# A change to a kernel

A Trainium2 kernel in raw Bass. Each change is traced through the code before it is run; then its result is given, and at the end why.

## The inputs

From the reference program:

~~~python
kernel_name = 'mk_conv_preact_d1_conv_nhwc128_r4_3df941'
_drawn_inputs = setup_inputs
def setup_inputs(seed: int=0):
    np.random.seed(seed)
    _w = jnp.asarray
    def _rec_inputs():
        import jax
        import jax.numpy as jnp
        _gk = jax.random.key(seed)
        x = -0.0003957 + 1 * jax.random.normal(jax.random.fold_in(_gk, 1), (32, 56, 56, 32), jnp.float32)
        return x
    x = _rec_inputs()
    def _L0_conv_setup():
        import jax, jax.numpy as jnp
        import numpy as np
        M_FILTERS = 5
        key = jax.random.key(seed)
        ks = jax.random.split(key, 5)
        X = jax.random.normal(ks[0], (32, 56, 56, 32), dtype=jnp.float32)
        W = jax.random.normal(ks[1], (3, 3, 32, 32), dtype=jnp.float32) * 0.1
        beta = jax.random.normal(ks[2], (3,), dtype=jnp.float32)
        v = jax.random.normal(ks[3], (3,), dtype=jnp.float32) * 0.1
        bias = jax.random.normal(ks[4], (3,), dtype=jnp.float32) * 0.1
        return {'X': X, 'W': W, 'beta': beta, 'v': v, 'bias': bias, 'stride': 1}
    _L0_conv_all = _L0_conv_setup()
    _L0_conv_in = {k: v for k, v in _L0_conv_all.items() if k in ('W', 'beta', 'v', 'bias')}
    del _L0_conv_all
    return {'x': x, 'L0_conv_W': _L0_conv_in['W'], 'L0_conv_beta': _L0_conv_in['beta'], 'L0_conv_v': _L0_conv_in['v'], 'L0_conv_bias': _L0_conv_in['bias']}
def setup_inputs(seed=0):
    import zlib
    import numpy as np
    out = dict(_drawn_inputs(seed))
    spreads = {}
    factors = {'L0_conv_bias': 34.0}
    for name, (base, spread) in spreads.items():
        noise = np.random.default_rng([zlib.crc32(name.encode()), seed]).standard_normal(out[name].shape)
        drawn = base * np.exp(spread * noise) if base else spread * noise
        out[name] = jnp.asarray(drawn.astype(out[name].dtype))
    for name, factor in factors.items():
        out[name] = (out[name] * factor).astype(out[name].dtype)
    return out
~~~

## The kernel

This version passes the check below. Parts that the changes do not touch are left out, as marked.

~~~python
from contextlib import ExitStack
import concourse.bass as bass
from concourse import mybir
FP32 = mybir.dt.float32
FP16 = mybir.dt.float16
ALU = mybir.AluOpType
ACT = mybir.ActivationFunctionType
AX = mybir.AxisListType
IMAGES, H, W, C = 32, 56, 56, 32
TAPS = 3
N_ACT = 3
M_FIL = 5
PAIRS = IMAGES // 2
ROWS = 2 * H
G = 4
BLOCKS = W // G
POS = BLOCKS * ROWS
HP = H + 2
BANK = 512
HALF_BLOCKS = [range(0, 8), range(8, 14)]
PER_BANK = [4, 3]
LEAD = 4
X_SLOTS, CH_SLOTS, S_SLOTS = 6, 3, 3
WARM = 4
GRID = 2.0 ** 9
LO_SCALE = 2.0 ** 10
W_SCALE = 2.0 ** 10
ROUND = 1.5 * 2.0 ** 23
GN_EPS = 1e-5
GC = C // 2
GP = GC * (M_FIL + 1)
def preact_conv_kernel(nc, x, w, beta, v, bias, out):
    ctx = ExitStack()
    with ctx:
        def sb(name, shape, dt=FP32):
            return ctx.enter_context(nc.sbuf_tensor(name, shape, dt))
        def ps(name, shape):
            return ctx.enter_context(nc.psum_tensor(name, shape, FP32))
        def sem(name):
            return ctx.enter_context(nc.semaphore(name))
# ... lines 41 to 61 left out
        same_ch_row = sb("same_ch_row", [128, C])
        ones = sb("ones", [128, 128])
        eps_col = sb("eps_col", [128, 1])
        params = sb("params", [128, 3, N_ACT])
        beta_bias = sb("beta_bias", [128, N_ACT])
        magn = sb("magn", [128, N_ACT])
        pick = sb("pick", [128, 2, N_ACT])
# ... lines 69 to 73 left out
        filt = sb("filt", [128, TAPS, 2, C, M_FIL + 1])
        gram_prod = sb("gram_prod", [GP, M_FIL + 1, GC])
        w_stat = sb("w_stat", [128, 16])
# ... lines 77 to 81 left out
        gram = sb("gram", [128, M_FIL, M_FIL + 1])
        outer = sb("outer", [128, M_FIL, M_FIL + 1])
        neg_row = sb("neg_row", [128, M_FIL, M_FIL + 1])
        inv = sb("inv", [128, M_FIL])
        size = sb("size", [128, 3])
        w_eff = sb("w_eff", [128, TAPS, 2, C])
        w_mm = sb("w_mm", [128, 3, TAPS, 2, C], FP16)
        w_edge = sb("w_edge", [128, 3, TAPS, 2, C], FP16)
        y_scale = sb("y_scale", [128, 1])
        y_const = sb("y_const", [128, 1])
        x_ps = ps("x_ps", [128, 2, BANK])
        y_ps = ps("y_ps", [128, 2, BANK])
        conv_ps = [ps(f"conv_ps{f}", [128, 2, BANK]) for f in range(2)]
        stat_ps = x_ps[:, 0, 464:464 + 6 * G]
        w_sum_ps = conv_ps[0][:, 0, 0:2]
        gram_ps = conv_ps[0][0:GP, 0, 0:GP]
        solve_ps = conv_ps[0][:, 1, 0:M_FIL * (M_FIL + 1)]
        x_left = [sem(f"x_left{i}") for i in range(X_SLOTS)]
        x_right = [sem(f"x_right{i}") for i in range(X_SLOTS)]
        x_transposed = sem("x_transposed")
        x_copied = sem("x_copied")
        lanes_ready = sem("lanes_ready")
        gathered = sem("gathered")
        moments_ready = sem("moments_ready")
# ... lines 106 to 110 left out
        hi_made, lo_made = sem("hi_made"), sem("lo_made")
# ... lines 112 to 119 left out
        same_ch_ready = sem("same_ch_ready")
# ... lines 121 to 123 left out
        divisor_ready, inverse_ready = sem("divisor_ready"), sem("inverse_ready")
        pool_vec = sem("pool_vec")
        params_loaded = sem("params_loaded")
        bias_loaded = sem("bias_loaded")
        w_loaded = sem("w_loaded")
        consts_ready = sem("consts_ready")
        w_lane_stats = sem("w_lane_stats")
# ... lines 131 to 136 left out
        corners_zero = sem("corners_zero")
        gram_made = sem("gram_made")
        gram_lanes = sem("gram_lanes")
        gram_summed = sem("gram_summed")
        w_ready = sem("w_ready")
        edge_zero, edge_ready = sem("edge_zero"), sem("edge_ready")
        y_scale_ready = sem("y_scale_ready")
# ... lines 144 to 146 left out
        IN_COLS = [slice(0, 32 * C), slice(32 * C, W * C)]
        OUT_COLS = [slice(0, 32 * C), slice(32 * C, W * C)]
        def real(q):
            return 0 <= q < PAIRS
        def half_bank(f):
            return PER_BANK[f] * ROWS
        def load_filter(eng, o):
            eng.dma_start(w_raw[C * o:C * (o + TAPS), :, o, :], w.rearrange("a k i o -> (k i) a o"))\
                .then_inc(w_loaded, 16)
        block = ctx.enter_context(nc.Block())
        @block.sync
        def _(sp):
            def load_x(q, f):
                s = q % X_SLOTS
                loaded = (x_left, x_right)[f][s]
                sp.dma_start(x_nat[s][:, IN_COLS[f]], x_pairs[q][:, IN_COLS[f]]).then_inc(loaded, 16)
                if f == 1:
                    sp.dma_start(x_nat[s][:, W * C:], x_pairs[q][:, 0:C]).then_inc(loaded, 16)
            def store(q, f):
                b = q % 2
                sp.wait_ge(y_added, 2 * q + f + 1)
                if f == 0:
                    sp.dma_start(out_pairs[q][:, C:33 * C], y_nat[b][:, 0:32 * C]).then_inc(y_stored[b], 16)
                else:
                    sp.dma_start(out_pairs[q][:, 33 * C:], y_nat[b][:, 32 * C:55 * C]).then_inc(y_stored[b], 16)
                    sp.dma_start(out_pairs[q][:, 0:C], y_nat[b][:, 55 * C:]).then_inc(y_stored[b], 16)
            def shift(q, part):
                b = q % S_SLOTS
                sp.wait_ge((hi_made, lo_made)[part], q + 1)
                done = (hi_shifted, lo_shifted)[part][b]
                sp.dma_start(s_odd[b][0:64, part], s_even[b][64:128, part]).then_inc(done, 16)
                sp.dma_start(s_odd[b][64:128, part, 0:26], s_even[b][0:64, part, 2:28]).then_inc(done, 16)
                sp.dma_start(s_odd[b][64:128, part, 26:28], s_even[b][0:64, part, 0:2]).then_inc(done, 16)
            load_filter(sp, 0)
            load_x(0, 0)
            load_x(0, 1)
            for q in range(1, X_SLOTS):
                load_x(q, 0)
                load_x(q, 1)
            for p in range(-2, PAIRS):
                if real(p):
                    store(p, 0)
                if real(p + 2):
                    shift(p + 2, 0)
                    shift(p + 2, 1)
                if real(p):
                    store(p, 1)
                    if real(p + X_SLOTS):
                        load_x(p + X_SLOTS, 0)
                        load_x(p + X_SLOTS, 1)
            for b in range(2):
                sp.wait_ge(y_stored[b], 48 * (PAIRS // 2))
        @block.gpsimd
        def _(pool):
# ... lines 201 to 206 left out
            def mark(ins):
                ins.then_inc(pool_vec, 1)
                done["n"] += 1
            def link(ins):
                mark(ins)
                pool.wait_ge(pool_vec, done["n"])
            def order_beta():
                pool.wait_ge(params_loaded, 32)
                mark(nc.gpsimd.tensor_copy(tmp[:, 1, :], params[:, 0, :]))
                mark(ts(tmp[:, 2, :], params[:, 1, :], 0.5, 0.5, ALU.subtract, ALU.mult))
                for n in range(N_ACT):
# ... lines 218 to 229 left out
                link(tt(tmp[:, 7:9, 0:2], src[:, :, 0:1].broadcast_to([128, 2, 2]),
                        pick[:, 0:1, 1:3].broadcast_to([128, 2, 2]), ALU.mult))
                tt(order[:, :, 1:3], tmp[:, 5:7, 0:2], tmp[:, 7:9, 0:2], ALU.add).then_inc(order_ready, 1)
                tt(order[:, :, 0:1], tmp[:, 3:5, 0:1], tmp[:, 3:5, 1:2], ALU.add).then_inc(order_ready, 1)
                pool.wait_ge(order_ready, 2)
                tt(order[:, :, 0:1], order[:, :, 0:1], tmp[:, 3:5, 2:3], ALU.add).then_inc(order_ready, 1)
                pool.wait_ge(order_ready, 3)
            def split_ratios():
# ... lines 238 to 270 left out
            pool.wait_ge(w_signed, M_FIL)
            pool.memset(filt[0:C, :, 1, :, 0:M_FIL], 0.0).then_inc(corners_zero, 1)
            pool.memset(filt[3 * C:4 * C, :, 0, :, 0:M_FIL], 0.0).then_inc(corners_zero, 1)
            pool.wait_ge(corners_zero, 2)
            weigh_low(0)
            pool.wait_ge(lo_weighed, 2)
            pool.wait_ge(w_ready, 3)
            for o in range(2):
                at = slice(64 * o, 64 * (o + 1))
                pool.tensor_copy(w_edge[at, :, :, o, :], w_mm[at, :, :, o, :]).then_inc(edge_ready, 1)
            pool.wait_ge(edge_ready, 2)
            for q in range(1, PAIRS):
                weigh_low(q)
        @block.scalar
        def _(act):
            load_filter(act, 1)
            act.dma_start(params[:, 1, :], v.partition_broadcast(128)).then_inc(params_loaded, 16)
            act.dma_start(params[:, 0, :], beta.partition_broadcast(128)).then_inc(params_loaded, 16)
            act.dma_start(params[:, 2, :], bias.partition_broadcast(128)).then_inc(bias_loaded, 16)
            def copy_in(q, f):
                k = 2 * q + f
                n = half_bank(f)
                at = HALF_BLOCKS[f].start * ROWS
                to = x_ch[q % CH_SLOTS][:].rearrange("p i a h -> p (i a h)")[:, at:at + 2 * n]
                if f == 0 and real(q - CH_SLOTS):
                    act.wait_ge(signed, 6 * (q - CH_SLOTS + 1))
                act.wait_ge(x_transposed, k + 1)
                act.activation(to.rearrange("p (b n) -> p b n", b=2), x_ps[:, :, 0:n],
                               ACT.Copy).then_inc(x_copied, 1)
            def sign(q, n):
                for a in range(2):
                    act.activation(signs[q % 2][:, n, :, a, :], x_ch[q % CH_SLOTS][:, :, a, :], ACT.Sign,
                                   bias=neg_thr[q % 2][:, n, a:a + 1]).then_inc(signed, 1)
            def take_root(q):
                act.wait_ge(moments_ready, 2 * (q + 1))
                act.activation(root[:], moments[q % 2][:, :, 1], ACT.Sqrt, bias=eps_col[:]).then_inc(root_ready, 1)
            def scale_out(p, f):
                k = 2 * p + f
                n = half_bank(f)
                act.wait_ge(conv_done, k + 1)
                if real(p - 1):
                    act.wait_ge(y_transposed, k - 1)
                act.activation(y_ch[f][:].rearrange("p (b n) -> p b n", b=2), conv_ps[f][:, :, 0:n], ACT.Copy,
                               scale=y_scale[:]).then_inc(y_scaled, 1)
            def begin_signs(q):
                act.wait_ge(thr_ready, 3 * (q + 1))
                if real(q - 2):
                    act.wait_ge(hi_made, q - 1)
                    act.wait_ge(lo_weighed, 2 * (q - 1))
                sign(q, 1)
            def sign_filter(m):
                act.wait_ge(w_bias_ready, m + 1)
                act.activation(filt[:, :, :, :, m], w_raw[:], ACT.Sign, bias=w_bias[:, m:m + 1]).then_inc(w_signed, 1)
            def step(p):
                if real(p + 2):
                    sign(p + 2, 2)
                if real(p):
                    scale_out(p, 1)
                if real(p + 2):
                    sign(p + 2, 0)
                if real(p + 3):
                    take_root(p + 3)
                if real(p + LEAD):
                    copy_in(p + LEAD, 0)
                    copy_in(p + LEAD, 1)
                if real(p + 3):
                    begin_signs(p + 3)
                if p == -1:
                    act.wait_ge(y_scale_ready, 1)
                if real(p + 1):
                    scale_out(p + 1, 0)
            act.wait_ge(w_var_ready, 1)
            act.activation(w_stat[:, 5:6], w_stat[:, 4:5], ACT.Sqrt).then_inc(w_root_ready, 1)
            for m in range(3):
                sign_filter(m)
            copy_in(0, 0)
            for m in range(3, M_FIL):
                sign_filter(m)
            copy_in(0, 1)
            act.wait_ge(consts_ready, 1)
            take_root(0)
            copy_in(1, 0)
            copy_in(1, 1)
            begin_signs(0)
            for p in range(-2, PAIRS):
                step(p)
        @block.vector
        def _(dve):
            done = {"n": 0}
            def mark(ins):
                ins.then_inc(vec, 1)
                done["n"] += 1
                return done["n"]
            def settle(n=None):
                dve.wait_ge(vec, done["n"] if n is None else n)
            def link(ins):
                mark(ins)
                settle()
# ... lines 369 to 373 left out
            nc.vector.memset(ones[:], 1.0)
            nc.vector.memset(eps_col[:], GN_EPS).then_inc(consts_ready, 1)
            def masks():
                dve.wait_ge(ident_ready, 1)
                mark(nc.vector.reduce_sum(own_group[:], ident[:].rearrange("p (g c) -> p g c", g=G), axis=AX.X))
                n = mark(nc.vector.reduce_sum(same_ch_row[:], ident[:].rearrange("p (g c) -> p c g", g=G), axis=AX.X))
                col = ident[0:GP, 0:GP].rearrange("p (c m) -> p m c", c=GC)
                mark(nc.vector.reduce_sum(own_filter[:], col[:, 0:M_FIL], axis=AX.X))
                mark(nc.vector.reduce_sum(same_col[:], col.rearrange("p m c -> p c m"), axis=AX.X))
                settle(n)
                nc.vector.tensor_copy(same_ch[:], same_ch_row[:].unsqueeze(1).broadcast_to([128, G, C]))\
                    .then_inc(same_ch_ready, 1)
            def filter_lanes():
                dve.wait_ge(w_loaded, 32)
                link(nc.vector.bn_stats(w_stat[0:96, 6:12], w_raw[0:96, :, 0, :]))
                link(nc.vector.bn_aggr(w_stat[0:96, 0:2], w_stat[0:96, 6:12]))
                link(tt(w_stat[0:96, 2:3], w_stat[0:96, 0:1], w_stat[0:96, 0:1], ALU.mult))
                tt(w_stat[0:96, 1:2], w_stat[0:96, 1:2], w_stat[0:96, 2:3], ALU.add).then_inc(w_lane_stats, 1)
            def filter_var():
                dve.wait_ge(w_summed, 1)
                link(ts(w_stat[:, 12:14], w_sum_ps, 1.0 / 96, None, ALU.mult))
                link(tt(w_stat[:, 3:4], w_stat[:, 12:13], w_stat[:, 12:13], ALU.mult))
                tt(w_stat[:, 4:5], w_stat[:, 13:14], w_stat[:, 3:4], ALU.subtract).then_inc(w_var_ready, 1)
            def filter_bias():
                dve.wait_ge(w_root_ready, 1)
                dve.wait_ge(w_var_ready, 1)
                link(nc.vector.reciprocal(w_stat[:, 14:15], w_stat[:, 5:6]))
                link(tt(w_stat[:, 14:15], w_stat[:, 14:15], w_stat[:, 4:5], ALU.mult))
                link(tt(w_stat[:, 15:16], w_stat[:, 14:15], w_stat[:, 5:6], ALU.add))
                for m in range(M_FIL):
                    u = -1.0 + m * 2.0 / (M_FIL - 1)
                    stt(w_bias[:, m:m + 1], w_stat[:, 15:16], 0.5 * u, w_stat[:, 12:13],
                        ALU.mult, ALU.subtract).then_inc(w_bias_ready, 1)
            def filter_gram():
                dve.wait_ge(gram_made, 1)
                link(tt(gram_prod[:], gram_ps.rearrange("p (c m) -> p m c", c=GC),
                        same_col[:].unsqueeze(1).broadcast_to([GP, M_FIL + 1, GC]), ALU.mult))
                link(nc.vector.reduce_sum(gram_lane[:], gram_prod[:], axis=AX.X))
                tt(gram_spread[:], own_filter[:].unsqueeze(2).broadcast_to([GP, M_FIL, M_FIL + 1]),
                   gram_lane[:].unsqueeze(1).broadcast_to([GP, M_FIL, M_FIL + 1]), ALU.mult).then_inc(gram_lanes, 1)
            def eliminate(m):
                r = M_FIL - 1 - m
                mark(nc.vector.reciprocal(inv[:, m:m + 1], gram[:, m, m:m + 1]))
                if r:
                    mark(tt(outer[:, m + 1:, m + 1:],
                            gram[:, m, m + 1:M_FIL].unsqueeze(2).broadcast_to([128, r, r + 1]),
                            gram[:, m, m + 1:].unsqueeze(1).broadcast_to([128, r, r + 1]), ALU.mult))
                settle()
                if r:
                    mark(stt(gram[:, m + 1:, m + 1:], outer[:, m + 1:, m + 1:], inv[:, m:m + 1],
                             gram[:, m + 1:, m + 1:], ALU.mult, ALU.subtract))
                n = done["n"]
                mark(ts(neg_row[:, m, m + 1:], gram[:, m, m + 1:], inv[:, m:m + 1], -1.0, ALU.mult, ALU.mult))
                settle(n)
            neg_alpha = neg_row[:, :, M_FIL]
            def substitute():
                settle()
                for m in range(M_FIL - 1, 0, -1):
                    link(stt(neg_alpha[:, 0:m], neg_row[:, 0:m, m], neg_alpha[:, m:m + 1], neg_alpha[:, 0:m],
                             ALU.mult, ALU.add))
            def filter_parts():
                neg_w = w_eff[:].rearrange("p a o c -> p (a o c)")
                fl = [filt[:, :, :, :, m].rearrange("p a o c -> p (a o c)") for m in range(M_FIL)]
                dve.wait_ge(corners_zero, 2)
                mark(stt(w_stat[:, 6:11], neg_alpha, -1.0, neg_alpha, ALU.mult, ALU.max))
                link(ts(neg_w, fl[0], neg_alpha[:, 0:1], None, ALU.mult))
                mark(nc.vector.reduce_sum(size[:, 0:1], w_stat[:, 6:11], axis=AX.X))
                link(stt(neg_w, fl[1], neg_alpha[:, 1:2], neg_w, ALU.mult, ALU.add))
                mark(nc.vector.reciprocal(size[:, 1:2], size[:, 0:1]))
                dve.wait_ge(order_ready, 3)
                ts(y_scale[:], size[:, 0:1], order[:, 0, 0:1], 1.0 / W_SCALE, ALU.mult, ALU.mult)\
                    .then_inc(y_scale_ready, 1)
                link(stt(neg_w, fl[2], neg_alpha[:, 2:3], neg_w, ALU.mult, ALU.add))
                mark(ts(size[:, 2:3], size[:, 1:2], -W_SCALE, None, ALU.mult))
                link(stt(neg_w, fl[3], neg_alpha[:, 3:4], neg_w, ALU.mult, ALU.add))
                link(stt(neg_w, fl[4], neg_alpha[:, 4:5], neg_w, ALU.mult, ALU.add))
                wm = [w_mm[:, i].rearrange("p a o c -> p (a o c)") for i in range(3)]
                ts(wm[0], neg_w, size[:, 2:3], None, ALU.mult).then_inc(w_ready, 1)
                dve.wait_ge(w_ready, 1)
                stt(wm[1], neg_w, size[:, 2:3], wm[0], ALU.mult, ALU.subtract).then_inc(w_ready, 1)
                ts(wm[2], wm[0], 1.0 / LO_SCALE, None, ALU.mult).then_inc(w_ready, 1)
                dve.wait_ge(bias_loaded, 16)
                dve.wait_ge(params_loaded, 32)
                mark(tt(beta_bias[:], params[:, 0, :], params[:, 2, :], ALU.mult))
                link(nc.vector.reduce_sum(w_stat[:, 0:1], neg_alpha, axis=AX.X))
                link(nc.vector.reduce_sum(w_stat[:, 1:2], beta_bias[:], axis=AX.X))
                mark(stt(y_const[:], w_stat[:, 0:1], -1.0, w_stat[:, 1:2], ALU.mult, ALU.mult))
            def flat(q, n):
                return signs[q % 2][:, n].rearrange("p i a h -> p (i a h)")
            def rows(t):
                return t[:].rearrange("p (r h) -> p r h", h=H)
            def inner(q, part):
                return s_even[q % S_SLOTS][:, part, :, 1:1 + H]
            def add_x(p, f):
                k = 2 * p + f
                n = PER_BANK[f] * 128
                at = OUT_COLS[f].start
                b = p % 2
                dve.wait_ge(y_transposed, k + 1)
                if f == 0 and real(p - 2):
                    dve.wait_ge(y_stored[b], 48 * (p // 2))
                stt(y_nat[b][:, at:at + 2 * n].rearrange("p (b n) -> p b n", b=2), y_ps[0:ROWS, :, 0:n],
                    y_const[0:ROWS, :],
                    x_nat[p % X_SLOTS][:, C + at:C + at + 2 * n].rearrange("p (b n) -> p b n", b=2),
                    ALU.add, ALU.add).then_inc(y_added, 1)
            def lane_moments(q, f):
                dve.wait_ge(x_copied, 2 * q + f + 1)
                i = HALF_BLOCKS[f]
                for a in range(2):
                    mark(nc.vector.bn_stats(raw_stats[q % 2][:, a, f, :],
                                            x_ch[q % CH_SLOTS][:, i.start:i.stop, a, :]))
            def spread_lanes(q):
                b = q % 2
                settle()
                for a in range(2):
                    mark(nc.vector.bn_aggr(lane_stats[b][:, a, 1:3],
                                           raw_stats[b][:, a].rearrange("p i s -> p (i s)")))
                settle()
                tt(spread_stats[b][:], own_group[:].unsqueeze(2).broadcast_to([128, G, 6]),
                   lane_stats[b][:].rearrange("p a s -> p (a s)").unsqueeze(1).broadcast_to([128, G, 6]),
                   ALU.mult).then_inc(lanes_ready, 1)
            def pair_moments(q):
                dve.wait_ge(gathered, q + 1)
                st = stat_ps.rearrange("p (g a s) -> p g a s", g=G, a=2)
                for a in range(2):
                    nc.vector.bn_aggr(moments[q % 2][:, a, :], st[:, :, a, :]).then_inc(moments_ready, 1)
            def invert_root(q):
                dve.wait_ge(root_ready, q + 1)
                return mark(nc.vector.reciprocal(inv_root[:], root[:]))
            def divide_variance(q, n):
                dve.wait_ge(moments_ready, 2 * (q + 1))
                settle(n)
                return mark(stt(twice_dev[:], moments[q % 2][:, :, 1], GN_EPS, inv_root[:], ALU.add, ALU.mult))
            def add_root(n):
                settle(n)
                return mark(tt(twice_dev[:], twice_dev[:], root[:], ALU.add))
            def make_thresholds(q, n):
                settle(n)
                for m in range(N_ACT):
                    stt(neg_thr[q % 2][:, m, :], twice_dev[:], order[:, 1, m:m + 1], moments[q % 2][:, :, 0],
                        ALU.mult, ALU.subtract).then_inc(thr_ready, 1)
            def thresholds(q):
                make_thresholds(q, add_root(divide_variance(q, invert_root(q))))
            def weigh_high(q):
                dve.wait_ge(signed, 6 * q + 2)
                mark(ts(hi_part[0][:], flat(q, 1), ratio_hi[:, 0:1], None, ALU.mult))
                dve.wait_ge(signed, 6 * q + 4)
                mark(ts(hi_part[1][:], flat(q, 2), ratio_hi[:, 1:2], None, ALU.mult))
            def sum_half(q):
                settle()
                tt(half_hi[:], hi_part[0][:], hi_part[1][:], ALU.add).then_inc(half_made, 1)
            def sum_high(q):
                dve.wait_ge(half_made, q + 1)
                dve.wait_ge(signed, 6 * q + 6)
                if real(q - S_SLOTS):
                    dve.wait_ge(conv_done, 2 * (q - S_SLOTS) + 2)
                tt(inner(q, 0), rows(half_hi), signs[q % 2][:, 0].rearrange("p i a h -> p (i a) h"), ALU.add)\
                    .then_inc(hi_made, 1)
            def sum_low(q):
                dve.wait_ge(lo_weighed, 2 * (q + 1))
                tt(inner(q, 1), rows(lo_part[0]), rows(lo_part[1]), ALU.add).then_inc(lo_made, 1)
            def step(p):
                q, r, t = p + 2, p + 3, p + LEAD
                if real(q):
                    weigh_high(q)
                    sum_half(q)
                if real(p):
                    add_x(p, 0)
                if real(r):
                    pair_moments(r)
                if real(q):
                    sum_high(q)
                if real(r):
                    make_thresholds(r, add_root(divide_variance(r, invert_root(r))))
                if real(p):
                    add_x(p, 1)
                if real(q):
                    sum_low(q)
                if p == -2:
                    filter_parts()
                if real(t):
                    lane_moments(t, 0)
                    lane_moments(t, 1)
                    spread_lanes(t)
            filter_lanes()
            masks()
            filter_var()
            filter_bias()
            lane_moments(0, 0)
            lane_moments(0, 1)
            spread_lanes(0)
            filter_gram()
            pair_moments(0)
            dve.wait_ge(divisor_ready, 1)
            nc.vector.reciprocal(tmp[:, 5, 2:3], tmp[:, 5, 1:2]).then_inc(inverse_ready, 1)
            dve.wait_ge(order_ready, 3)
            thresholds(0)
            dve.wait_ge(gram_summed, 1)
            link(nc.vector.tensor_copy(gram[:], solve_ps.rearrange("p (m n) -> p m n", m=M_FIL)))
            eliminate(0)
            eliminate(1)
            lane_moments(1, 0)
            eliminate(2)
            lane_moments(1, 1)
            spread_lanes(1)
            eliminate(3)
            eliminate(4)
            substitute()
            dve.wait_ge(ratios_ready, 3)
            dve.wait_ge(pads_ready, 2 * S_SLOTS)
            for p in range(-2, PAIRS):
                step(p)
        @block.tensor
        def _(pe):
            def bring_in(q, f):
                k = 2 * q + f
                s = q % X_SLOTS
                if f == 0:
                    pe.wait_ge(x_left[s], 16 * (q // X_SLOTS + 1))
                else:
                    pe.wait_ge(x_right[s], 32 * (q // X_SLOTS + 1))
                if k:
                    pe.wait_ge(x_copied, k)
                for j, i in enumerate(HALF_BLOCKS[f]):
                    at = (j % PER_BANK[f]) * ROWS
                    last = nc.tensor.transpose(x_ps[:, j // PER_BANK[f], at:at + ROWS],
                                               x_nat[s][:, 128 * i:128 * (i + 1)], ident[0:ROWS, 0:ROWS])
                last.then_inc(x_transposed, 1)
            def gather_lanes(q):
                pe.wait_ge(lanes_ready, q + 1)
                if q:
                    pe.wait_ge(moments_ready, 2 * q)
                nc.tensor.matmul(stat_ps, same_ch[:].rearrange("p g c -> p (g c)"),
                                 spread_stats[q % 2][:].rearrange("p g s -> p (g s)"),
                                 start=True, stop=True).then_inc(gathered, 1)
            PRODUCTS = [(0, 0), (0, 1), (1, 2)]
            def convolve(p, f):
                b = p % S_SLOTS
                if f == 0:
                    pe.wait_ge(hi_made, p + 1)
                    pe.wait_ge(hi_shifted[b], 48 * (p // S_SLOTS + 1))
                if real(p - 1):
                    pe.wait_ge(y_scaled, 2 * (p - 1) + f + 1)
                if p == 0 and f == 1:
                    pe.wait_ge(edge_ready, 2)
                for j in range(2):
                    n = PER_BANK[f]
# ... lines 621 to 624 left out
                    for i, (part, kind) in enumerate(PRODUCTS):
                        if f == 0 and j == 0 and part == 1:
                            pe.wait_ge(lo_made, p + 1)
                            pe.wait_ge(lo_shifted[b], 48 * (p // S_SLOTS + 1))
                        if p == 0 and f == 0 and j == 0:
                            pe.wait_ge(w_ready, i + 1)
                        for t in range(TAPS):
# ... lines 632 to 639 left out
                            if at_edge:
                                we = w_edge[:, kind, t].rearrange("p o c -> p (o c)")
                                last = nc.tensor.matmul(high[:, m * ROWS:n * ROWS], we,
                                                        s_odd[b][:, part, r0 + 2 * m:r0 + 2 * n, t:t + H],
                                                        start=False, stop=end)
                last.then_inc(conv_done, 1)
            def bring_out(p, f):
                k = 2 * p + f
                pe.wait_ge(y_scaled, k + 1)
                if k:
                    pe.wait_ge(y_added, k)
                for j in range(len(HALF_BLOCKS[f])):
                    at = (j % PER_BANK[f]) * 128
                    last = nc.tensor.transpose(y_ps[0:ROWS, j // PER_BANK[f], at:at + 128],
                                               y_ch[f][:, j * ROWS:(j + 1) * ROWS], ident[:])
                last.then_inc(y_transposed, 1)
            def step(p):
                if real(p):
                    convolve(p, 1)
                    bring_out(p, 0)
                if p == -1:
                    pe.wait_ge(hi_made, 1)
                    for _ in range(WARM):
                        nc.tensor.matmul(y_ps[:, 1, 0:128], ones[:], ones[:], start=True, stop=True)
                if real(p + LEAD):
                    bring_in(p + LEAD, 0)
                if real(p + 3) and p != -1:
                    gather_lanes(p + 3)
                if real(p + 1):
                    convolve(p + 1, 0)
                if p == -1:
                    gather_lanes(2)
                if real(p):
                    bring_out(p, 1)
                if real(p + LEAD):
                    bring_in(p + LEAD, 1)
            pe.wait_ge(w_lane_stats, 1)
            pe.wait_ge(consts_ready, 1)
            nc.tensor.matmul(w_sum_ps, ones[0:96, :], w_stat[0:96, 0:2], start=True, stop=True)\
                .then_inc(w_summed, 1)
            pe.wait_ge(ident_ready, 1)
            bring_in(0, 0)
            bring_in(0, 1)
            pe.wait_ge(w_signed, M_FIL)
            pe.wait_ge(w_copied, 1)
            pe.wait_ge(w_var_ready, 1)
            for a in range(TAPS):
                for h in range(C // GC):
                    col = slice(GC * h, GC * (h + 1))
                    fc = filt[0:96, a, 0, col, :].rearrange("p c m -> p (c m)")
                    last = nc.tensor.matmul(gram_ps, fc, fc, start=a + h == 0,
                                            stop=(a + 1) * (h + 1) == TAPS * (C // GC))
            last.then_inc(gram_made, 1)
            pe.wait_ge(same_ch_ready, 1)
            bring_in(1, 0)
            gather_lanes(0)
            pe.wait_ge(gram_lanes, 1)
            nc.tensor.matmul(solve_ps, ones[0:GP, :], gram_spread[:].rearrange("p m n -> p (m n)"),
                             start=True, stop=True).then_inc(gram_summed, 1)
            bring_in(1, 1)
            for p in range(-2, PAIRS):
                step(p)
_INS = ["x", "L0_conv_W", "L0_conv_beta", "L0_conv_v", "L0_conv_bias"]
def kernel(**inputs):
    import numpy as np
    import concourse.bacc as bacc
    from concourse.bass_utils import run_bass_kernel_spmd
    nc = bacc.Bacc("TRN2", target_bir_lowering=False, num_devices=1)
    arrays, args = {}, []
    for name in _INS:
        a = np.ascontiguousarray(inputs[name])
        arrays[f"in_{name}"] = a
        args.append(nc.dram_tensor(f"in_{name}", a.shape, mybir.dt.from_np(a.dtype), kind="ExternalInput").ap())
    out = nc.dram_tensor("out_0", inputs["x"].shape, FP32, kind="ExternalOutput").ap()
    preact_conv_kernel(nc, *args, out)
    r = run_bass_kernel_spmd(nc, [arrays], core_ids=[0])
    return r.results[0]["out_0"]
~~~

## The check

Each version is built for the chip and then run in the instruction-level simulator with its race detector on. The run must end, and the outputs must be finite and agree with the reference within bounds. A version can fail by a data race, a semaphore race, a deadlock, NaN or inf, wrong values, a read of memory that it has not written, or a refusal by the build. The simulator fills memory that was never written with NaN and refuses most reads of bytes that still belong to an earlier tile.

## Change 1, to the kernel above

~~~diff
--- before.py
+++ after.py
@@ -19,8 +19,7 @@
 BANK = 512
 HALF_BLOCKS = [range(0, 8), range(8, 14)]
 PER_BANK = [4, 3]
-LEAD = 4
-X_SLOTS, CH_SLOTS, S_SLOTS = 6, 3, 3
+X_SLOTS, CH_SLOTS, S_SLOTS = 7, 4, 3
 WARM = 4
 GRID = 2.0 ** 9
 LO_SCALE = 2.0 ** 10
@@ -62,6 +61,7 @@
         same_ch_row = sb("same_ch_row", [128, C])
         ones = sb("ones", [128, 128])
         eps_col = sb("eps_col", [128, 1])
+        params_row = sb("params_row", [1, 3, N_ACT])
         params = sb("params", [128, 3, N_ACT])
         beta_bias = sb("beta_bias", [128, N_ACT])
         magn = sb("magn", [128, N_ACT])
@@ -84,6 +84,7 @@
         neg_row = sb("neg_row", [128, M_FIL, M_FIL + 1])
         inv = sb("inv", [128, M_FIL])
         size = sb("size", [128, 3])
+        w_parts = sb("w_parts", [128, TAPS * 2 * C, M_FIL])
         w_eff = sb("w_eff", [128, TAPS, 2, C])
         w_mm = sb("w_mm", [128, 3, TAPS, 2, C], FP16)
         w_edge = sb("w_edge", [128, 3, TAPS, 2, C], FP16)
@@ -95,6 +96,7 @@
         stat_ps = x_ps[:, 0, 464:464 + 6 * G]
         w_sum_ps = conv_ps[0][:, 0, 0:2]
         gram_ps = conv_ps[0][0:GP, 0, 0:GP]
+        params_ps = conv_ps[1][:, 0, 0:3 * N_ACT]
         solve_ps = conv_ps[0][:, 1, 0:M_FIL * (M_FIL + 1)]
         x_left = [sem(f"x_left{i}") for i in range(X_SLOTS)]
         x_right = [sem(f"x_right{i}") for i in range(X_SLOTS)]
@@ -124,7 +126,8 @@
         divisor_ready, inverse_ready = sem("divisor_ready"), sem("inverse_ready")
         pool_vec = sem("pool_vec")
         params_loaded = sem("params_loaded")
-        bias_loaded = sem("bias_loaded")
+        params_spread = sem("params_spread")
+        params_ready = sem("params_ready")
         w_loaded = sem("w_loaded")
         consts_ready = sem("consts_ready")
         w_lane_stats = sem("w_lane_stats")
@@ -211,7 +214,7 @@
                 mark(ins)
                 pool.wait_ge(pool_vec, done["n"])
             def order_beta():
-                pool.wait_ge(params_loaded, 32)
+                pool.wait_ge(params_ready, 1)
                 mark(nc.gpsimd.tensor_copy(tmp[:, 1, :], params[:, 0, :]))
                 mark(ts(tmp[:, 2, :], params[:, 1, :], 0.5, 0.5, ALU.subtract, ALU.mult))
                 for n in range(N_ACT):
@@ -284,10 +287,9 @@
         @block.scalar
         def _(act):
             load_filter(act, 1)
-            act.dma_start(params[:, 1, :], v.partition_broadcast(128)).then_inc(params_loaded, 16)
-            act.dma_start(params[:, 0, :], beta.partition_broadcast(128)).then_inc(params_loaded, 16)
-            act.dma_start(params[:, 2, :], bias.partition_broadcast(128)).then_inc(bias_loaded, 16)
-            def copy_in(q, f):
+            for i, t in enumerate((beta, v, bias)):
+                act.dma_start(params_row[:, i, :], t.unsqueeze(0)).then_inc(params_loaded, 16)
+            def copy_in(q, f, ps=x_ps):
                 k = 2 * q + f
                 n = half_bank(f)
                 at = HALF_BLOCKS[f].start * ROWS
@@ -295,7 +297,7 @@
                 if f == 0 and real(q - CH_SLOTS):
                     act.wait_ge(signed, 6 * (q - CH_SLOTS + 1))
                 act.wait_ge(x_transposed, k + 1)
-                act.activation(to.rearrange("p (b n) -> p b n", b=2), x_ps[:, :, 0:n],
+                act.activation(to.rearrange("p (b n) -> p b n", b=2), ps[:, :, 0:n],
                                ACT.Copy).then_inc(x_copied, 1)
             def sign(q, n):
                 for a in range(2):
@@ -330,29 +332,35 @@
                     sign(p + 2, 0)
                 if real(p + 3):
                     take_root(p + 3)
-                if real(p + LEAD):
-                    copy_in(p + LEAD, 0)
-                    copy_in(p + LEAD, 1)
+                if real(p + 5):
+                    copy_in(p + 5, 0)
+                if real(p + 1):
+                    scale_out(p + 1, 0)
+                if real(p + 5):
+                    copy_in(p + 5, 1)
                 if real(p + 3):
                     begin_signs(p + 3)
-                if p == -1:
-                    act.wait_ge(y_scale_ready, 1)
-                if real(p + 1):
-                    scale_out(p + 1, 0)
             act.wait_ge(w_var_ready, 1)
             act.activation(w_stat[:, 5:6], w_stat[:, 4:5], ACT.Sqrt).then_inc(w_root_ready, 1)
-            for m in range(3):
+            for m in range(M_FIL):
                 sign_filter(m)
             copy_in(0, 0)
-            for m in range(3, M_FIL):
-                sign_filter(m)
-            copy_in(0, 1)
+            copy_in(0, 1, y_ps)
+            copy_in(1, 0, conv_ps[1])
             act.wait_ge(consts_ready, 1)
             take_root(0)
-            copy_in(1, 0)
-            copy_in(1, 1)
             begin_signs(0)
-            for p in range(-2, PAIRS):
+            copy_in(1, 1, y_ps)
+            sign(0, 2)
+            sign(0, 0)
+            copy_in(2, 0)
+            copy_in(2, 1, conv_ps[1])
+            take_root(1)
+            begin_signs(1)
+            copy_in(3, 0, y_ps)
+            copy_in(3, 1)
+            act.wait_ge(y_scale_ready, 1)
+            for p in range(-1, PAIRS):
                 step(p)
         @block.vector
         def _(dve):
@@ -411,49 +419,55 @@
                 link(nc.vector.reduce_sum(gram_lane[:], gram_prod[:], axis=AX.X))
                 tt(gram_spread[:], own_filter[:].unsqueeze(2).broadcast_to([GP, M_FIL, M_FIL + 1]),
                    gram_lane[:].unsqueeze(1).broadcast_to([GP, M_FIL, M_FIL + 1]), ALU.mult).then_inc(gram_lanes, 1)
+            def pivot(m):
+                r = M_FIL - 1 - m
+                n = mark(nc.vector.reciprocal(inv[:, m:m + 1], gram[:, m, m:m + 1]))
+                if r:
+                    n = mark(tt(outer[:, m + 1:, m + 1:],
+                                gram[:, m, m + 1:M_FIL].unsqueeze(2).broadcast_to([128, r, r + 1]),
+                                gram[:, m, m + 1:].unsqueeze(1).broadcast_to([128, r, r + 1]), ALU.mult))
+                return n
+            def reduce(m, n):
+                settle(n)
+                if m < M_FIL - 1:
+                    n = mark(stt(gram[:, m + 1:, m + 1:], outer[:, m + 1:, m + 1:], inv[:, m:m + 1],
+                                 gram[:, m + 1:, m + 1:], ALU.mult, ALU.subtract))
+                mark(ts(neg_row[:, m, m + 1:], gram[:, m, m + 1:], inv[:, m:m + 1], -1.0, ALU.mult, ALU.mult))
+                return n
             def eliminate(m):
-                r = M_FIL - 1 - m
-                mark(nc.vector.reciprocal(inv[:, m:m + 1], gram[:, m, m:m + 1]))
-                if r:
-                    mark(tt(outer[:, m + 1:, m + 1:],
-                            gram[:, m, m + 1:M_FIL].unsqueeze(2).broadcast_to([128, r, r + 1]),
-                            gram[:, m, m + 1:].unsqueeze(1).broadcast_to([128, r, r + 1]), ALU.mult))
+                settle(reduce(m, pivot(m)))
+            neg_alpha = neg_row[:, :, M_FIL]
+            def substitute(m):
                 settle()
-                if r:
-                    mark(stt(gram[:, m + 1:, m + 1:], outer[:, m + 1:, m + 1:], inv[:, m:m + 1],
-                             gram[:, m + 1:, m + 1:], ALU.mult, ALU.subtract))
-                n = done["n"]
-                mark(ts(neg_row[:, m, m + 1:], gram[:, m, m + 1:], inv[:, m:m + 1], -1.0, ALU.mult, ALU.mult))
+                mark(stt(neg_alpha[:, 0:m], neg_row[:, 0:m, m], neg_alpha[:, m:m + 1], neg_alpha[:, 0:m],
+                         ALU.mult, ALU.add))
+            def weigh_filters():
+                dve.wait_ge(corners_zero, 2)
+                settle()
+                fl = filt[:].rearrange("p a o c m -> p (a o c) m")[:, :, 0:M_FIL]
+                mark(stt(w_stat[:, 6:11], neg_alpha, -1.0, neg_alpha, ALU.mult, ALU.max))
+                return mark(tt(w_parts[:], fl, neg_alpha.unsqueeze(1).broadcast_to([128, TAPS * 2 * C, M_FIL]),
+                               ALU.mult))
+            def sum_filters(n):
                 settle(n)
-            neg_alpha = neg_row[:, :, M_FIL]
-            def substitute():
-                settle()
-                for m in range(M_FIL - 1, 0, -1):
-                    link(stt(neg_alpha[:, 0:m], neg_row[:, 0:m, m], neg_alpha[:, m:m + 1], neg_alpha[:, 0:m],
-                             ALU.mult, ALU.add))
-            def filter_parts():
-                neg_w = w_eff[:].rearrange("p a o c -> p (a o c)")
-                fl = [filt[:, :, :, :, m].rearrange("p a o c -> p (a o c)") for m in range(M_FIL)]
-                dve.wait_ge(corners_zero, 2)
-                mark(stt(w_stat[:, 6:11], neg_alpha, -1.0, neg_alpha, ALU.mult, ALU.max))
-                link(ts(neg_w, fl[0], neg_alpha[:, 0:1], None, ALU.mult))
                 mark(nc.vector.reduce_sum(size[:, 0:1], w_stat[:, 6:11], axis=AX.X))
-                link(stt(neg_w, fl[1], neg_alpha[:, 1:2], neg_w, ALU.mult, ALU.add))
-                mark(nc.vector.reciprocal(size[:, 1:2], size[:, 0:1]))
+                return mark(nc.vector.reduce_sum(w_eff[:].rearrange("p a o c -> p (a o c)"), w_parts[:], axis=AX.X))
+            def filter_sizes(n):
+                settle(n)
+                link(nc.vector.reciprocal(size[:, 1:2], size[:, 0:1]))
+                n = mark(ts(size[:, 2:3], size[:, 1:2], -W_SCALE, None, ALU.mult))
                 dve.wait_ge(order_ready, 3)
                 ts(y_scale[:], size[:, 0:1], order[:, 0, 0:1], 1.0 / W_SCALE, ALU.mult, ALU.mult)\
                     .then_inc(y_scale_ready, 1)
-                link(stt(neg_w, fl[2], neg_alpha[:, 2:3], neg_w, ALU.mult, ALU.add))
-                mark(ts(size[:, 2:3], size[:, 1:2], -W_SCALE, None, ALU.mult))
-                link(stt(neg_w, fl[3], neg_alpha[:, 3:4], neg_w, ALU.mult, ALU.add))
-                link(stt(neg_w, fl[4], neg_alpha[:, 4:5], neg_w, ALU.mult, ALU.add))
+                settle(n)
+            def split_filters():
+                neg_w = w_eff[:].rearrange("p a o c -> p (a o c)")
                 wm = [w_mm[:, i].rearrange("p a o c -> p (a o c)") for i in range(3)]
                 ts(wm[0], neg_w, size[:, 2:3], None, ALU.mult).then_inc(w_ready, 1)
                 dve.wait_ge(w_ready, 1)
                 stt(wm[1], neg_w, size[:, 2:3], wm[0], ALU.mult, ALU.subtract).then_inc(w_ready, 1)
                 ts(wm[2], wm[0], 1.0 / LO_SCALE, None, ALU.mult).then_inc(w_ready, 1)
-                dve.wait_ge(bias_loaded, 16)
-                dve.wait_ge(params_loaded, 32)
+            def output_const():
                 mark(tt(beta_bias[:], params[:, 0, :], params[:, 2, :], ALU.mult))
                 link(nc.vector.reduce_sum(w_stat[:, 0:1], neg_alpha, axis=AX.X))
                 link(nc.vector.reduce_sum(w_stat[:, 1:2], beta_bias[:], axis=AX.X))
@@ -512,11 +526,10 @@
                 for m in range(N_ACT):
                     stt(neg_thr[q % 2][:, m, :], twice_dev[:], order[:, 1, m:m + 1], moments[q % 2][:, :, 0],
                         ALU.mult, ALU.subtract).then_inc(thr_ready, 1)
-            def thresholds(q):
-                make_thresholds(q, add_root(divide_variance(q, invert_root(q))))
-            def weigh_high(q):
+            def weigh_first(q):
                 dve.wait_ge(signed, 6 * q + 2)
                 mark(ts(hi_part[0][:], flat(q, 1), ratio_hi[:, 0:1], None, ALU.mult))
+            def weigh_second(q):
                 dve.wait_ge(signed, 6 * q + 4)
                 mark(ts(hi_part[1][:], flat(q, 2), ratio_hi[:, 1:2], None, ALU.mult))
             def sum_half(q):
@@ -533,60 +546,93 @@
                 dve.wait_ge(lo_weighed, 2 * (q + 1))
                 tt(inner(q, 1), rows(lo_part[0]), rows(lo_part[1]), ALU.add).then_inc(lo_made, 1)
             def step(p):
-                q, r, t = p + 2, p + 3, p + LEAD
+                q, r, t = p + 2, p + 3, p + 4
                 if real(q):
-                    weigh_high(q)
+                    weigh_first(q)
+                    weigh_second(q)
                     sum_half(q)
                 if real(p):
                     add_x(p, 0)
                 if real(r):
                     pair_moments(r)
+                if real(t):
+                    lane_moments(t, 0)
                 if real(q):
                     sum_high(q)
                 if real(r):
-                    make_thresholds(r, add_root(divide_variance(r, invert_root(r))))
+                    n = invert_root(r)
+                if real(q):
+                    sum_low(q)
+                if real(r):
+                    make_thresholds(r, add_root(divide_variance(r, n)))
                 if real(p):
                     add_x(p, 1)
-                if real(q):
-                    sum_low(q)
-                if p == -2:
-                    filter_parts()
                 if real(t):
-                    lane_moments(t, 0)
                     lane_moments(t, 1)
                     spread_lanes(t)
             filter_lanes()
             masks()
             filter_var()
             filter_bias()
+            dve.wait_ge(params_spread, 1)
+            nc.vector.tensor_copy(params[:].rearrange("p i n -> p (i n)"), params_ps).then_inc(params_ready, 1)
             lane_moments(0, 0)
+            filter_gram()
             lane_moments(0, 1)
             spread_lanes(0)
-            filter_gram()
+            dve.wait_ge(gram_summed, 1)
+            link(nc.vector.tensor_copy(gram[:], solve_ps.rearrange("p (m n) -> p m n", m=M_FIL)))
+            eliminate(0)
             pair_moments(0)
             dve.wait_ge(divisor_ready, 1)
             nc.vector.reciprocal(tmp[:, 5, 2:3], tmp[:, 5, 1:2]).then_inc(inverse_ready, 1)
+            k = pivot(1)
+            n = invert_root(0)
+            k = reduce(1, k)
+            n = divide_variance(0, n)
+            settle(k)
+            k = pivot(2)
+            n = add_root(n)
+            k = reduce(2, k)
             dve.wait_ge(order_ready, 3)
-            thresholds(0)
-            dve.wait_ge(gram_summed, 1)
-            link(nc.vector.tensor_copy(gram[:], solve_ps.rearrange("p (m n) -> p m n", m=M_FIL)))
-            eliminate(0)
-            eliminate(1)
+            make_thresholds(0, n)
             lane_moments(1, 0)
-            eliminate(2)
+            settle(k)
+            k = reduce(3, pivot(3))
             lane_moments(1, 1)
+            settle(k)
+            reduce(4, pivot(4))
             spread_lanes(1)
-            eliminate(3)
-            eliminate(4)
-            substitute()
+            substitute(4)
             dve.wait_ge(ratios_ready, 3)
             dve.wait_ge(pads_ready, 2 * S_SLOTS)
-            for p in range(-2, PAIRS):
+            weigh_first(0)
+            substitute(3)
+            substitute(2)
+            weigh_second(0)
+            sum_half(0)
+            substitute(1)
+            pair_moments(1)
+            sum_high(0)
+            n = invert_root(1)
+            sum_low(0)
+            n = divide_variance(1, n)
+            k = weigh_filters()
+            n = add_root(n)
+            k = sum_filters(k)
+            make_thresholds(1, n)
+            filter_sizes(k)
+            split_filters()
+            lane_moments(2, 0)
+            lane_moments(2, 1)
+            spread_lanes(2)
+            output_const()
+            for p in range(-1, PAIRS):
                 step(p)
         @block.tensor
         def _(pe):
-            def bring_in(q, f):
-                k = 2 * q + f
+            def bring_in(q, f, ps=x_ps, copied=None):
+                k = 2 * q + f if copied is None else copied
                 s = q % X_SLOTS
                 if f == 0:
                     pe.wait_ge(x_left[s], 16 * (q // X_SLOTS + 1))
@@ -596,7 +642,7 @@
                     pe.wait_ge(x_copied, k)
                 for j, i in enumerate(HALF_BLOCKS[f]):
                     at = (j % PER_BANK[f]) * ROWS
-                    last = nc.tensor.transpose(x_ps[:, j // PER_BANK[f], at:at + ROWS],
+                    last = nc.tensor.transpose(ps[:, j // PER_BANK[f], at:at + ROWS],
                                                x_nat[s][:, 128 * i:128 * (i + 1)], ident[0:ROWS, 0:ROWS])
                 last.then_inc(x_transposed, 1)
             def gather_lanes(q):
@@ -657,12 +703,8 @@
                 if real(p):
                     convolve(p, 1)
                     bring_out(p, 0)
-                if p == -1:
-                    pe.wait_ge(hi_made, 1)
-                    for _ in range(WARM):
-                        nc.tensor.matmul(y_ps[:, 1, 0:128], ones[:], ones[:], start=True, stop=True)
-                if real(p + LEAD):
-                    bring_in(p + LEAD, 0)
+                if real(p + 5):
+                    bring_in(p + 5, 0)
                 if real(p + 3) and p != -1:
                     gather_lanes(p + 3)
                 if real(p + 1):
@@ -671,15 +713,18 @@
                     gather_lanes(2)
                 if real(p):
                     bring_out(p, 1)
-                if real(p + LEAD):
-                    bring_in(p + LEAD, 1)
+                if real(p + 5):
+                    bring_in(p + 5, 1)
             pe.wait_ge(w_lane_stats, 1)
             pe.wait_ge(consts_ready, 1)
             nc.tensor.matmul(w_sum_ps, ones[0:96, :], w_stat[0:96, 0:2], start=True, stop=True)\
                 .then_inc(w_summed, 1)
+            pe.wait_ge(params_loaded, 48)
+            nc.tensor.matmul(params_ps, ones[0:1, :], params_row[:].rearrange("p i n -> p (i n)"),
+                             start=True, stop=True).then_inc(params_spread, 1)
             pe.wait_ge(ident_ready, 1)
             bring_in(0, 0)
-            bring_in(0, 1)
+            bring_in(0, 1, y_ps, 0)
             pe.wait_ge(w_signed, M_FIL)
             pe.wait_ge(w_copied, 1)
             pe.wait_ge(w_var_ready, 1)
@@ -690,14 +735,27 @@
                     last = nc.tensor.matmul(gram_ps, fc, fc, start=a + h == 0,
                                             stop=(a + 1) * (h + 1) == TAPS * (C // GC))
             last.then_inc(gram_made, 1)
-            pe.wait_ge(same_ch_ready, 1)
-            bring_in(1, 0)
-            gather_lanes(0)
+            pe.wait_ge(params_ready, 1)
+            bring_in(1, 0, conv_ps[1], 0)
             pe.wait_ge(gram_lanes, 1)
             nc.tensor.matmul(solve_ps, ones[0:GP, :], gram_spread[:].rearrange("p m n -> p (m n)"),
                              start=True, stop=True).then_inc(gram_summed, 1)
-            bring_in(1, 1)
-            for p in range(-2, PAIRS):
+            pe.wait_ge(same_ch_ready, 1)
+            pe.wait_ge(x_copied, 1)
+            gather_lanes(0)
+            bring_in(1, 1, y_ps, 2)
+            pe.wait_ge(moments_ready, 2)
+            bring_in(2, 0, x_ps, 3)
+            bring_in(2, 1, conv_ps[1], 3)
+            pe.wait_ge(x_copied, 5)
+            gather_lanes(1)
+            bring_in(3, 0, y_ps, 5)
+            pe.wait_ge(moments_ready, 4)
+            bring_in(3, 1, x_ps, 6)
+            pe.wait_ge(hi_made, 1)
+            for _ in range(WARM):
+                nc.tensor.matmul(conv_ps[0][:, 1, 0:128], ones[:], ones[:], start=True, stop=True)
+            for p in range(-1, PAIRS):
                 step(p)
 _INS = ["x", "L0_conv_W", "L0_conv_beta", "L0_conv_v", "L0_conv_bias"]
 def kernel(**inputs):
~~~

### Trace

1. Hunks in order.
- Constants: `LEAD` goes; `X_SLOTS` 6→7, `CH_SLOTS` 3→4.
- New SBUF `params_row` [1,3,3] and `w_parts` [128,192,5]; `params_ps` = `conv_ps[1]` bank 0, columns 0:9; `bias_loaded` replaced by `params_spread` and `params_ready`.
- Pool: `order_beta` waits `params_ready`.
- ACT: three small loads; `copy_in` takes a PSUM source; new prologue; loop from -1; `scale_out(p+1,0)` moves between the two copies.
- DVE: pivot/reduce split, filter sum through `w_parts`, new prologue, reordered step.
- PE: `bring_in` takes a target and a copy count; parameter matmul; new prologue; warm-up in `conv_ps[0]` bank 1; input lead of 5.

2. Parameters. Is every value written before use? ACT loads beta, v, bias into rows 0, 1, 2, each [1,3], 16 apiece. PE waits for `params_loaded` 48, the full total of three DMAs, which the Trainium skill gives as the point where all data has landed. `ones[0:1,:]` against nine columns gives [128,9]. DVE waits `params_spread`, copies, and increments `params_ready`; Pool waits on it. DVE later reads `params` in `output_const` with no wait on that semaphore itself, but it has passed `order_ready >= 3`, which Pool raises after waiting for `params_ready`. The read is ordered.

3. Does the new Pool wait close a cycle? DVE reaches the copy after `w_loaded`, `ident_ready`, `w_summed` and `w_root_ready`. PE gives `w_summed` and `params_spread` before its own `ident_ready` wait. ACT's root precedes the filter signs. Only `ident_ready` might come from Pool; where Pool builds it relative to `order_beta` is in left-out lines. Nothing printed shows a cycle, and this order stays a residual risk.

4. PSUM reuse by count. ACT copies in order (0,0),(0,1),(1,0),(1,1),(2,0),(2,1),(3,0),(3,1), so `x_copied` runs 1..8. PE transposes in the same order, so `x_transposed >= k+1` matches.
- `y_ps`: (0,1), then (1,1) after count 2, then (3,0) after 5 (4 needed).
- `conv_ps[1]`: parameters, then (1,0) after `params_ready`, then (2,1) after count 3.
- `x_ps`: (0,0), gather 0 after count 1, (2,0) after `moments_ready` 2, gather 1 after count 5, (3,1) after `moments_ready` 4.
- `bring_in(4,0)` waits k=8, which covers every borrowed bank before `convolve(0,1)` and `bring_out(0,0)`.
Widths: f=0 uses 448 columns, f=1 336; statistics start at 464. No live value is overwritten.

5. Can `gather_lanes(2)` hit bank 0 while ACT copies (4,0)? `bring_in(4,0)` precedes it and nothing orders that copy with the gather; columns differ, 0:448 against 464:488. The Trainium skill says such same-bank accesses can collide on the chip. The earlier version, by its own printed lines, had the same unordered pair with (3,0) and gather 2, and that version is stated to pass this check; the change adds waits in the prologue and no new pair kind. The exposure is therefore unchanged in kind but its timing moves, so it remains a small doubt.

6. Prologue liveness. `make_thresholds(0)` needs root 0, which ACT issues after copying (1,0); PE supplies (1,0) after `params_ready`, before waiting `gram_lanes`. DVE has already issued `filter_gram`, so `gram_summed` arrives. `lane_moments(1,1)` needs count 4: ACT passes `begin_signs(0)` on `thr_ready` 3, already issued. PE gives (1,1) after gather 0. `pair_moments(1)` needs gather 1, which needs `lanes_ready` 2 and count 5; ACT copies (2,0) after pair-0 signs, and those need only threshold 0. `sum_low(0)` needs `weigh_low(0)`, placed before Pool's `w_ready` wait. No cycle. The gram matmul still waits `w_copied`, and DVE awaited that gram before `inverse_ready` in both versions.

7. ACT's `y_scale_ready` wait. DVE reaches `filter_sizes` using root 1 and no later ACT product. `begin_signs(1)` needs `thr_ready` 6, issued before `filter_sizes`. It passes.

8. Elimination, by hand. `pivot(1)` returns the mark of `outer`, later than the reciprocal; `reduce(1,k)` settles both. The returned mark is the gram update, settled before `pivot(2)`. The interleaved root work writes only `inv_root`, `twice_dev`. `pivot(3)` follows `settle(k)`; m=4 returns the reciprocal mark and writes only `neg_row[:,4,5:]`. `substitute` runs 4,3,2,1, each after `settle()`. Is the last link lost by replacing `link` with `mark`? `weigh_filters` begins with `settle()`, so no.

9. Filters. `filt` becomes [128,192,5] times a broadcast [128,1,5]; `corners_zero` 2 covers the corners. `sum_filters(k)` settles the product and the earlier magnitude, sums both. `filter_sizes(k)` settles `size` and `w_eff`; `size[:,2:3]` is settled before `split_filters`. Signs: sum of filt·neg_alpha times -W_SCALE/size equals the old value. `y_const` is settled by `sum_half(1)` before `add_x(0,0)`.

10. Step p=-1. PE: `bring_in(4,0)` k=8, `convolve(0,0)`, `gather_lanes(2)`, `bring_in(4,1)` k=9. ACT: signs reach 12, root 2 needs `moments_ready` 6, copy (4,0) needs signed 6, `scale_out(0,0)` needs `conv_done` 1, copy (4,1), then `begin_signs(2)` needs `thr_ready` 9. DVE: signed 8, 10; gather 3; x_copied 7; signed 12; root; `lo_weighed` 4; thresholds; x_copied 8. Pool's `weigh_low(1)` needs `w_ready` 3, already given. All meet.

11. Middle and end. At p=2, `bring_in(7,0)` uses slot 0, `x_left[0] >= 32`; SP reloads it after `store(0,1)`, which waits `y_added` 2. Copy (7,0) overwrites `x_ch` slot 3 after signed 24, all pair-3 signs. `sum_high(4)` waits `conv_done` 4, completed in PE step 1. `scale_out(3,0)` waits `y_transposed` 5, from `bring_out(2,0)`, before PE's `convolve(3,0)`. At p=10 the last input is pair 15; from 11 on, inputs are guarded off, and p=15 leaves only signless output work. `moments`, `neg_thr` and `raw_stats` alternate by two, and the signed and marked waits precede each overwrite.

12. Was the removed `hi_made` warm-up wait lost? It stands before the loop. The warm matmuls write `conv_ps[0]` bank 1 after DVE copied `solve_ps`, since `hi_made` comes later on the same DVE queue behind settles. Convolution's start flags are in left-out lines.

13. Space: growth per partition is 7296 + 6272 + 3840 + 36 = 17444 B. The left-out dtypes of `signs` and the parts prevent a total.

14. Weighing: no printed line yields a fault. The riskiest new access is the borrowed `conv_ps[1]`, closed by `params_ready`, count 3 and the k=8 wait before the convolution. Remaining risks are the unseen Pool order, the space total and shifted bank timing. The forecast is a pass.

Verdict before the run: it passes the check (chance of passing: 84 in 100).

### Result

The version failed with a data race.

~~~text
PsumBankConflict: PSUM bank conflict (core 0): PE WRITE(x_ps) and the earlier Activation READ(x_ps) both use PSUM bank 0, partitions 0-31, and nothing orders them: the earlier instruction is Activation instruction #157 and engine PE is only synchronized with Activation instructions through #156.
Prior Instruction I-783 : ACT Activation wait:S[x_transposed]>=32 out=[dt.float32@x_ch3_set+896:[[1568, 128], [1, 672]]] in=[dt.float32@x_ps_set:[[1024, 128], [512, 2], [1, 336]], 0, 1, 0] func=ActivationFunctionType.Copy  update:S[x_copied]++1
Current Instruction I-3237 :  PE Matmult wait:S[moments_ready]>=28 out=[dt.float32@x_ps_set+464:[[1024, 128], [1, 24]]] in=[dt.float32@spread_stats0_set:[[24, 128], [1, 24]], dt.float32@same_ch_set:[[128, 128], [1, 128]]] start_tensor_calc=True stop_tensor_calc=True tile_size=(128, 128) tile_position=(0, 0)  update:S[gathered]++1
~~~

## Trying a fix

The ACT read waits `x_transposed` 32 and fills `x_ch3`+896: `copy_in(15, 1)`. The PE write waits `moments_ready` 28: `gather_lanes(14)`, PE step 11. With `gather_lanes(p + 3)` kept and input moved to `p + 5`, the preceding `bring_in(p + 5, 0)` supplies the wait for every earlier copy. At p=11 it is guarded off. `lanes_ready` 15 then covers copies only through pair 14, so PE knows of `x_copied` 31, through `bring_in(15, 1)`, but not 32. In the old lead of 4, `gather_lanes(15)` was the first gather without input, and `lanes_ready` 16 implied all 32 copies. A repair must supply count 32 before gather 14; an `elif` does so only where input has ended. Earlier gathers keep their bring-in wait, and prologue gathers wait for 1 and 5.

~~~diff
--- before.py
+++ after.py
@@ -706,4 +706,6 @@
                 if real(p + 5):
                     bring_in(p + 5, 0)
+                elif real(p + 3):
+                    pe.wait_ge(x_copied, 2 * PAIRS)
                 if real(p + 3) and p != -1:
                     gather_lanes(p + 3)
~~~

At p=11 PE now waits for all 32 copies before gather 14; at p=12 the wait is redundant. No cycle appears: copy (15,1) needs (15,1) transposed and `convolve(11, 0)`, both issued in PE step 10, and root 13, fed by gather 13 there. `pair_moments(14)` follows that gather, so its read is ordered too. The remaining risk is a fault in the last steps that this one hid; they otherwise keep the steady-state waits. Chance of passing: 90 in 100.

The patched version passed the check.

The run confirms that the `elif` wait cures the fault; the patched version was not run on a chip. It gives up only the overlap of gather 14, and PE work queued behind it, with `copy_in(15, 1)`; at p=12 it adds no order. "A repair must supply count 32" is too narrow: `scale_out(11, 0)` issued after both copies would carry that order through `y_scaled` 23, which no run tested.

## Why change 1 failed

The rule that decides the case is on the Trainium skill's PSUM page: two engines must be ordered per bank and quadrant, not per address. Columns 0:336 and 464:488 of bank 0 are disjoint, and the rule still holds.

The longer lead is one half of the fault. The other is the moved `scale_out(p + 1, 0)`. `bring_out(11, 0)` runs before gather 14 and waits `y_scaled` 23, which is `scale_out(11, 0)`; the change put that before `copy_in(15, 1)` on ACT, so PE stays one ACT instruction short. Before the change `scale_out(p + 1, 0)` followed both copies, so `bring_out(12, 0)` ordered gather 15 a second time.

The page reports errors and wrong read data even at disjoint columns, so on a chip the failing version could report an error, and the copy could read wrong data, if the two overlap (not run).

The trace in hindsight. Step 11 stopped too early. It wrote "from 11 on, inputs are guarded off" and never listed the wait lost with them, while two gathers still run. Step 1 had recorded that `scale_out(p+1,0)` moved between the two copies, but no step asked what PE inferred from `y_scaled`.

Step 5 was false. It said "nothing orders that copy with the gather" for (4,0) and gather 2, and alleged the same of the old version. `take_root(2)` waits `moments_ready` 6, hence `gathered` 3, and precedes the copy on ACT; step 10 itself lists that wait. The old code has that order for (3,0). Step 5 then set its bank-0 doubt aside as "unchanged in kind", without checking the second-half copy at the loop's end.

Step 14's "no printed line yields a fault" was false as a result: the printed waits give no order between `copy_in(15, 1)` and gather 14, the message confirms that none exists, and the patched version passes with that wait added.

To carry over. When a change alters a pipeline's lead or moves an instruction whose semaphore another engine awaits, recount what that engine's waits still cover for each instruction that uses the shared PSUM bank, above all in the last trips, where guarded-off work takes its waits with it.
